# A change to a kernel

A Trainium2 kernel in raw Bass. Each change is traced through the code before it is run; then its result is given, and at the end why.

## The inputs

From the reference program:

~~~python
kernel_name = 'mk_metaformer_d4_conv_nchw256_r4_7f69bf'
~~~

The reference program's inputs, by name, type and shape:

~~~text
x: float32 [16, 64, 16, 16]
L0_conv_memory: float32 [1, 64, 1, 16]
L0_conv_W_qkv: float32 [384, 64]
L0_conv_W_out: float32 [64, 128]
L0_conv_b_out: float32 [64]
L0_conv_ln_g: float32 [64]
L0_conv_ln_b: float32 [64]
L0_ffn_router_w: float32 [8, 64]
L0_ffn_w1: float32 [8, 682, 64]
L0_ffn_w2: float32 [8, 64, 682]
L0_ffn_w3: float32 [8, 682, 64]
L1_conv_q1_w: float32 [32, 32]
L1_conv_q1_b: float32 [32]
L1_conv_q2_w: float32 [32, 32]
L1_conv_q2_b: float32 [32]
L1_conv_k1_w: float32 [32, 32]
L1_conv_k1_b: float32 [32]
L1_conv_k2_w: float32 [32, 32]
L1_conv_k2_b: float32 [32]
L1_conv_v1_w: float32 [32, 32]
L1_conv_v1_b: float32 [32]
L1_conv_v2_w: float32 [32, 32]
L1_conv_v2_b: float32 [32]
L1_conv_proj1_w: float32 [32, 32]
L1_conv_proj1_b: float32 [32]
L1_conv_proj2_w: float32 [32, 32]
L1_conv_proj2_b: float32 [32]
L1_conv_logit_scale: float32 [8, 1, 1]
L1_conv_mlp_w1: float32 [32, 2]
L1_conv_mlp_b1: float32 [32]
L1_conv_mlp_w2: float32 [8, 32]
L1_ffn_gate_w: float32 [64, 8]
L1_ffn_gate_b: float32 [8]
L1_ffn_W1: float32 [8, 64, 128]
L1_ffn_b1: float32 [8, 128]
L1_ffn_W2: float32 [8, 128, 64]
L1_ffn_b2: float32 [8, 64]
L2_conv_W: float32 [64, 64]
L2_conv_bias: float32 [64]
L2_ffn_Wg: float32 [64, 8]
L2_ffn_bg: float32 [8]
L2_ffn_W1: float32 [8, 64, 256]
L2_ffn_b1: float32 [8, 256]
L2_ffn_W2: float32 [8, 256, 64]
L2_ffn_b2: float32 [8, 64]
L3_conv_W: float32 [64, 64, 3, 3]
L3_ffn_router_w: float32 [8, 64]
L3_ffn_w1: float32 [8, 64, 64]
L3_ffn_b1: float32 [8, 64]
L3_ffn_w2: float32 [8, 64, 64]
L3_ffn_b2: float32 [8, 64]
~~~

## The kernel

This version passes the check below. Parts that the changes do not touch are left out, as marked.

~~~python
from contextlib import ExitStack
import numpy as np
import concourse.bass as bass
from concourse import mybir
F32 = mybir.dt.float32
F16 = mybir.dt.float16
BF16 = mybir.dt.bfloat16
ALU = mybir.AluOpType
ACT = mybir.ActivationFunctionType
AX = mybir.AxisListType
P = 128
C = 64
KC = C + 1
B = 16
SIDE = 16
N = SIDE * SIDE
T = B * N
NT = T // P
TPG = 4
GROUPS = NT // TPG
GTOK = TPG * P
BANK = 512
E = 8
# ... lines 24 to 28 left out
H_L0, H_L1, H_L2 = 682, 128, 256
# ... lines 30 to 39 left out
TOKEN_SCALE, WEIGHT_SCALE = 1024.0, 64.0
UNSCALE = 1.0 / (TOKEN_SCALE * WEIGHT_SCALE)
STAGE = 512
# ... lines 43 to 56 left out
    def link(self, ins):
        ins.then_inc(self.sem, 1)
        self.k += 1
        at = self.base + self.k - self.start * self.per
        if self.i is None:
            self.base, self.k = at, 0
        self.eng.wait_ge(self.sem, at if self.i is None else self.i * self.per + at)
def metaformer(nc, x, ident, wt_rank, selector_d, sort_d, rows_d, slots_d, L0, F0, L1, F1, L2, F2, L3, F3, out):
    ctx = ExitStack()
    with ctx:
# ... lines 67 to 70 left out
        ps = ctx.enter_context(nc.psum_tensor("ps", [P, 8, BANK], F32))
# ... lines 72 to 75 left out
        idn16 = sb("idn16", [P, P], F16)
# ... lines 77 to 81 left out
        rt = sb("rt", [P, 6, NT, E])
# ... lines 83 to 85 left out
        w16 = sb("w16", [P, 2, 2 * HIDDEN0], F16)
        w_stage = sb("w_stage", [P, 4 * STAGE])
        w2 = sb("w2", [P, E * TILES0 * C])
        x16 = sb("x16", [P, T], F16)
# ... lines 90 to 95 left out
        router16 = sb("router16", [P, 2, E], F16)
# ... lines 97 to 114 left out
        b_ps, b_act, b_dram = (sem(f"bias_{n}") for n in ("ps", "act", "dram"))
# ... lines 116 to 147 left out
        s_scaled, s_turned = sem("norm_scaled"), sem("norm_turned")
        norms = [0]
        s_high = sem("norm_high")
        x_done = sem("l0_x_done")
        tokens_summed = sem("norm_tokens_summed")
        highs = [0]
        def norm_stage(eps, stacked=False, prepare=None, beside=None):
            hi0 = highs[0]
# ... lines 156 to 159 left out
            halves = [slice(h * NT // 2, (h + 1) * NT // 2) for h in range(2)]
# ... lines 161 to 165 left out
                    def _(sp):
                        load(sp, "x", x_tok[:, :, :], x)
                        for dst, src in ((tab, L1["tab"]), (m1, L1["m1"]), (m2, L1["m2"])):
                            load(sp, "bias", dst, src)
                        load(sp, "const", idn[:, :], ident)
                        load(sp, "const", rank[:, :], wt_rank)
                        load(sp, "f", sel32, selector_d)
                        load_small(sp, F0)
                        for half in range(2):
                            load(sp, "f", qvk_w[half * C:(half + 1) * C, :], L0[0])
                        for dst, src in ((memory, L0[2]), (out_w, L0[1]), (head_mask, L0[3])):
                            load(sp, "f", dst[:, :], src)
                        load(sp, "f", ln_rows[:, :, :], L0[4].unsqueeze(0).broadcast_to((P, 3, C)))
                if prepare is not None:
                    @block.sync
                    def _(sp):
                        prepare_experts(prepare, sp=sp)
                if beside is not None:
                    @block.sync
                    def _(sp):
                        beside.sync(sp)
# ... lines 187 to 259 left out
                def _(pool):
                    if n0 == 0:
                        pool_chain.on(pool).link(nc.gpsimd.memset(neg_half[:, :], -0.5))
                    for h, s in enumerate(halves):
                        pool.wait_ge(s_var, 2 * n0 + h + 1)
                        nc.gpsimd.tensor_tensor(st[:, 3, s], st[:, 2, s],
                                                neg_half[:, :].broadcast_to((P, NT // 2)),
                                                ALU.pow).then_inc(s_rstd, 1)
                    if n0 == 0:
                        nc.gpsimd.memset(gate_parts[:, :, :], 0.0)
                    if beside is not None:
                        beside.gpsimd(pool)
# ... lines 272 to 297 left out
        g_scaled, g_turned, g_high, g_copied = (sem(f"group_norm_{n}") for n in ("scaled", "turned", "high", "copied"))
# ... lines 299 to 359 left out
            def copy(self, act, g):
                act.wait_ge(g_turned, g + (self.n0 + 1))
                if self.stacked:
                    nc.scalar.activation(x16[0:C, self.columns(g)], ps[0:C, self.bank, :], ACT.Copy,
                                         scale=TOKEN_SCALE).then_inc(g_high, 1)
                else:
                    nc.scalar.copy(xn_ch[0:C, self.columns(g)], ps[0:C, self.bank, :]).then_inc(g_copied, 1)
# ... lines 367 to 402 left out
            def copy(self, act, g):
                act.wait_ge(g_turned, g + (self.n0 + 1))
                nc.scalar.activation(x16[0:C, self.columns(g)], self.turned(g), ACT.Copy,
                                     scale=TOKEN_SCALE).then_inc(g_high, 1)
# ... lines 407 to 439 left out
        def linear_attention():
# ... lines 441 to 476 left out
            with nc.Block() as block:
                @block.scalar
                def _(act):
                    c = act_chain.on(act)
                    act.wait_ge(loaded["f"], want["f"])
                    nc.scalar.activation(qvk16[:, 0, :], qvk_w[:, :], ACT.Copy, scale=WEIGHT_SCALE).then_inc(l0_setup, 1)
# ... lines 483 to 638 left out
                def _(dve):
                    c = dve_chain.on(dve)
                    dve.wait_ge(l0_setup, QVK_HIGH)
                    nc.vector.scalar_tensor_tensor(qvk16[:, 1, :], qvk_w[:, :], WEIGHT_SCALE, qvk16[:, 0, :],
                                                   ALU.mult, ALU.subtract).then_inc(qvk_low, 1)
# ... lines 644 to 663 left out
                    def maxima(g):
# ... lines 665 to 673 left out
                        nc.vector.tensor_tensor(q_tok[:, :, :, :], q_ps,
                                                q_st[:, 0, :, :].unsqueeze(3).broadcast_to((P, TPG, HEADS0, DH0)),
                                                ALU.subtract).then_inc(q_shifted, 1)
# ... lines 677 to 694 left out
                    def scaled(g):
# ... lines 696 to 739 left out
        router_ps, exp_in, exp_done = (sem(f"moe_{n}") for n in ("router_ps", "exp_in", "exp_done"))
# ... lines 741 to 744 left out
        at = dict.fromkeys(("phase", "tiles", "acts", "ys", "turns", "gated", "added", "chunks", "small"), 0)
        def load_small(eng, F):
            _, _, w2_d, b1_d, b2_d, router_d, router_b_d = F
            load(eng, "f", w2[:, 0:w2_d.shape[1]], w2_d)
            for half in range(2):
                load(eng, "f", router_w[half * C:(half + 1) * C, :], router_d)
            load(eng, "f", router_b[:, :], router_b_d.broadcast_to((P, E)))
# ... lines 752 to 758 stand in the diff
                for n, (src, _) in enumerate(chunks):
                    m = n0 + n
                    width = src.shape[1]
# ... lines 762 to 768 stand in the diff
                    if only is not None and n != only:
                        continue
# ... lines 771 to 777 stand in the diff
                    if only is not None and n != only:
                        continue
                    m = n0 + n
# ... lines 781 to 787 stand in the diff
            out = []
            for base, w_d in ((0, F[0]), (HIDDEN0, F[1])):
                if w_d is not None:
                    for c in range(0, w_d.shape[1], STAGE):
                        out.append((w_d[:, c:c + STAGE], base + c))
            return out
        routes = [0]
        def route(dve, c, bank, gating):
            dve.wait_ge(router_ps, routes[0] + 1)
            logits, ex = rt[:, 0, :, :], rt[:, 1, :, :]
            hot1, hot2, tmp, rest = (rt[:, n, :, :] for n in (2, 3, 4, 5))
            mx, r1, total, top, inv, inv2 = (rs[:, n, :] for n in range(6))
# ... lines 800 to 807 left out
            nc.vector.tensor_tensor(ex, logits, wide(mx), ALU.subtract).then_inc(exp_in, 1)
# ... lines 809 to 818 left out
            dve.wait_ge(exp_done, routes[0] + 1)
# ... lines 820 to 834 left out
        def half_tables(h):
            s = token_halves[h]
            return [rt[:, n, s, :] for n in range(6)], [rs[:, n, s] for n in range(6)]
        def half_wide(v):
            return v.unsqueeze(2).broadcast_to((P, NT // 2, E))
        half_ranks = rank[:, :].unsqueeze(1).broadcast_to((P, NT // 2, E))
        def half_router(pe, h, bank):
            for t in range(token_halves[h].start, token_halves[h].stop):
                for part in range(2):
                    last = nc.tensor.matmul(ps[:, bank, t * E:(t + 1) * E], x16[:, t * P:(t + 1) * P],
                                            router16[:, part, :], start=(part == 0), stop=(part == 1))
            last.then_inc(router_ps, 1)
        def half_exp(act, h):
            act.wait_ge(exp_in, at["phase"] + h + 1)
            ex = rt[:, 1, token_halves[h], :]
            nc.scalar.activation(ex, ex, ACT.Exp).then_inc(exp_done, 1)
        def half_logits(dve, c, h, bank):
            (logits, ex, *_), (mx, *_) = half_tables(h)
            dve.wait_ge(router_ps, routes[0] + h + 1)
            at_ps = ps[:, bank, h * NT // 2 * E:(h + 1) * NT // 2 * E].rearrange("p (t e) -> p t e", e=E)
            c.link(nc.vector.scalar_tensor_tensor(logits, at_ps, UNSCALE,
                                                  router_b[:, :].unsqueeze(1).broadcast_to((P, NT // 2, E)),
                                                  ALU.mult, ALU.add))
            c.link(nc.vector.tensor_reduce(mx, logits, AX.X, ALU.max))
            nc.vector.tensor_tensor(ex, logits, half_wide(mx), ALU.subtract).then_inc(exp_in, 1)
        def half_hot(c, h, second):
            (logits, _, hot1, hot2, tmp, rest), (mx, r1, *_) = half_tables(h)
            c.link(nc.vector.tensor_tensor(tmp, rest if second else logits, half_wide(mx), ALU.is_equal))
            c.link(nc.vector.tensor_tensor(tmp, tmp, half_ranks, ALU.mult))
            c.link(nc.vector.tensor_reduce(r1, tmp, AX.X, ALU.max))
            c.link(nc.vector.tensor_tensor(hot2 if second else hot1, half_ranks, half_wide(r1), ALU.is_equal))
        def half_rest(c, h):
            (logits, _, hot1, _, _, rest), (mx, *_) = half_tables(h)
            c.link(nc.vector.scalar_tensor_tensor(rest, hot1, -3e38, logits, ALU.mult, ALU.add))
            c.link(nc.vector.tensor_reduce(mx, rest, AX.X, ALU.max))
        def half_sums(dve, c, h):
            (_, ex, hot1, hot2, _, _), (_, _, total, top, _, _) = half_tables(h)
            c.link(nc.vector.tensor_tensor(hot1, hot1, hot2, ALU.add))
            dve.wait_ge(exp_done, routes[0] + h + 1)
# ... lines 874 to 879 stand in the diff
            c.link(nc.vector.tensor_tensor(top, top, inv, ALU.mult))
            c.link(nc.vector.tensor_scalar(top, top, 1e-12, None, ALU.max))
            c.link(nc.vector.reciprocal(inv2, top))
            c.link(nc.vector.tensor_tensor(inv, inv, inv2, ALU.mult))
            c.link(nc.vector.tensor_tensor(hot1, hot1, half_wide(inv), ALU.mult))
        def half_parts(c, h):
            hot1 = rt[:, 2, token_halves[h], :]
            for n, p_at in enumerate(PARTS_AT):
                part = gate_parts[:, token_halves[h], p_at:p_at + E]
                if n == 2:
                    nc.vector.tensor_copy(part, hot1).then_inc(parts_ready, 1)
# ... lines 891 to 899 left out
                    last.then_inc(gates_ps, 1)
# ... lines 901 to 907 stand in the diff
            LOGITS, Y0, Y_RING = 7, 4, 3
            UNROLLED = PPB > 1
            hid = sbl("hid", [P, RING, GTOK])
# ... lines 911 to 917 stand in the diff
            at["turns"] += NP * GROUPS
            at["added"] += 3 * NP * GROUPS
            expert_tile = [(2 * (n // TPP) + n % 2) * tiles_per_expert + n % TPP // 2 for n in range(J)]
            gates = rt[:, 2, :, :]
# ... lines 922 to 935 left out
            def batch_pairs(s, i, behind):
                q = (s - behind) * PPB
                if isinstance(i, int) and not 0 <= i * NP + q < NP * GROUPS:
# ... lines 939 to 942 left out
            def y_before():
# ... lines 944 to 949 stand in the diff
                        step(i, s)
# ... lines 951 to 956 left out
            with nc.Block() as block:
                @block.gpsimd
                def _(pool):
                    with pool.Fori(0, GROUPS) as g:
                        norm.power(pool, g)
# ... lines 962 to 972 stand in the diff
                        if later(count, BATCH):
                            pe.wait_ge(h_act, count + (a0 - BATCH))
                        for part in range(2):
                            last = nc.tensor.matmul(ps[:, n % BATCH, :], w16[:, part, col:col + P], xg,
                                                    start=(part == 0), stop=(part == 1))
# ... lines 978 to 1009 left out
                        up(*tile)
# ... lines 1011 to 1018 stand in the diff
                        nc.scalar.activation(hid[:, n % RING, :], ps[:, n % BATCH, :], func,
# ... lines 1020 to 1026 left out
                    def step(i, s):
# ... lines 1028 to 1030 left out
                            norm.square(act, g)
                        for tile in batch_tiles(s, i, 1):
# ... lines 1033 to 1045 stand in the diff
                        nc.vector.tensor_tensor(
                            gated[:, :, :, :], ps[:, y_bank(p, pair), :].rearrange("p (t a c) -> p t a c", t=TPG, a=2),
# ... lines 1048 to 1050 left out
                        for half in range(2):
                            dve.wait_ge(added, pair * 3 + (m0 - 2 + half))
                            nc.vector.tensor_tensor(xg, xg, gated[:, :, half, :], ALU.add).then_inc(added, 1)
                        dve.wait_ge(added, pair * 3 + m0)
                    def step(i, s):
# ... lines 1056 to 1061 left out
                            norm.scale(dve, g)
                        if (g := group_of(s, i, N_AT)) is not None:
# ... lines 1064 to 1070 stand in the diff
            act_h = sbl("act_h", [P, 4, GTOK])
            hid = sbl("hid", [P, 4, GTOK])
            y_sb = sbl("y_sb", [P, GTOK])
            p0, v0, y0, t0, d0, m0 = at["phase"], at["tiles"], at["ys"], at["turns"], at["gated"], at["added"]
            a0 = at["acts"]
# ... lines 1076 to 1082 left out
            at["tiles"] += J * GROUPS
            at["acts"] += J * GROUPS
            H_BANKS, GATE, YT, Y, LOGITS = 2, 2, 5, 6, 7
# ... lines 1086 to 1112 left out
            with nc.Block() as block:
                @block.tensor
                def _(pe):
                    def hidden(i, k):
# ... lines 1117 to 1119 left out
                        col = tiles[j][0]
# ... lines 1121 to 1137 left out
                    def down(i, k):
# ... lines 1139 to 1150 left out
                        for n in (j - 1, j):
                            half = (n + 1) % 2
# ... lines 1153 to 1199 left out
                def _(dve):
# ... lines 1201 to 1208 left out
                    def step(i, k):
# ... lines 1210 to 1216 left out
                        if (g := group_of(k, i, Y_ADD)) is not None:
# ... lines 1218 to 1221 left out
                            for half in range(2):
                                dve.wait_ge(added, g * 3 + (m0 + half + 1))
                                nc.vector.tensor_tensor(xg, xg, yt[:, :, half, :], ALU.add).then_inc(added, 1)
# ... lines 1225 to 1244 left out
        def cast_small(act, dve, biases):
            n = at["cast"]
            if act is not None:
                act.wait_ge(loaded["f"], want["f"])
                nc.scalar.activation(router16[:, 0, :], router_w[:, :], ACT.Copy, scale=WEIGHT_SCALE).then_inc(s_cast, 1)
# ... lines 1250 to 1261 left out
        def prepare_experts(F, sp=None, act=None, dve=None):
            split_weights(chunks_of(F), (sp, act, dve))
            cast_small(act, dve, F[4].shape[0] == KG)
# ... lines 1265 to 1274 left out
        def routed_experts():
# ... lines 1276 to 1287 left out
            def split_high(act, n):
                act.wait_ge(w_loaded[n % 2], 32 * (n // 2 + 1))
                nc.scalar.activation(w16[:, 0, n * CHUNK0:(n + 1) * CHUNK0],
                                     w_stage[:, n % 2 * CHUNK0:(n % 2 + 1) * CHUNK0], ACT.Copy,
                                     scale=WEIGHT_SCALE).then_inc(w_high_e, 1)
            def split_low(dve, n):
                dve.wait_ge(w_high_e, n + 1)
                nc.vector.scalar_tensor_tensor(w16[:, 1, n * CHUNK0:(n + 1) * CHUNK0],
                                               w_stage[:, n % 2 * CHUNK0:(n % 2 + 1) * CHUNK0], WEIGHT_SCALE,
                                               w16[:, 0, n * CHUNK0:(n + 1) * CHUNK0], ALU.mult,
                                               ALU.subtract).then_inc(w_split, 1)
# ... lines 1299 to 1318 left out
            take = sbl("take", [P, COLS0], mybir.dt.uint32)
# ... lines 1320 to 1346 left out
            n0, hi0 = norms[0], highs[0]
# ... lines 1348 to 1350 left out
            at["tiles"] += NB * 3
# ... lines 1352 to 1354 left out
            halves = [slice(h * NT // 2, (h + 1) * NT // 2) for h in range(2)]
            X16, LOGITS, PREFIX, LIST, SPARE = 0, 4, 5, 6, 7
# ... lines 1357 to 1362 left out
            with nc.Block() as block:
# ... lines 1364 to 1480 left out
                def _(dve):
# ... lines 1482 to 1486 left out
                    def low(q):
                        dve.wait_ge(s_high, hi0 + q + 1)
                        nc.vector.tensor_tensor(xs[:, quarters[q], C:2 * C], xn_tok[:, quarters[q], :],
                                                xs[:, quarters[q], 0:C], ALU.subtract).then_inc(s_routing, 1)
# ... lines 1491 to 1501 left out
                    dve.wait_ge(s_turned, GROUPS * n0 + 4 * 3 + 4)
                    nc.vector.tensor_copy(x16[:, 3 * 8 * P:], ps[:, X16 + 3, :].bitcast(F16)).then_inc(s_copied, 1)
# ... lines 1504 to 1506 left out
                    hot1, hot2, tmp, rest = (rt[:, n, :, :] for n in (2, 3, 4, 5))
                    mx, r1, total, top, inv, inv2 = (rs[:, n, :] for n in range(6))
# ... lines 1509 to 1512 left out
                    nc.vector.tensor_tensor(ex, logits, wide_all(mx), ALU.subtract).then_inc(s_routing, 1)
# ... lines 1514 to 1534 left out
                    own, first, last_, base = (blocks[:, n, :] for n in range(4))
# ... lines 1536 to 1544 left out
                    slot, raw, col = (pos[:, n, :, :] for n in range(3))
# ... lines 1546 to 1573 left out
                    n1, flat, second, free = (found[:, n, :] for n in range(4))
# ... lines 1575 to 1629 left out
                def _(pe):
                    def turn_tokens(q):
                        pe.wait_ge(s_routing, LOW + q + 1)
                        for t in range(8 * q, 8 * q + 8):
                            last = nc.tensor.transpose(ps[:, X16 + q, :].bitcast(F16)[:, t % 8 * P:(t % 8 + 1) * P],
                                                       xs[:, t, :], idn16[:, :])
                        last.then_inc(s_turned, 4)
# ... lines 1637 to 1684 left out
                    def up(b, q, n, e):
# ... lines 1686 to 1689 left out
                        for a in range(2):
                            tail = 2 * n + a == FULL0
                            for w in range(1 if tail else 2):
                                o = ps[:, (H1, H3)[w] + (q + n) % 2, a * BLK:(a + 1) * BLK]
                                col = e * (UP0 * P) + (2 * FULL0 if tail else w * FULL0 + 2 * n + a) * P
# ... lines 1695 to 1733 left out
                    stream(step)
# ... lines 1735 to 1771 stand in the diff
            scale = sbl("scale", [P, 2 * HEADS1])
            qk = sbl("qk", [P, NT, 2 * C])
            vals = sbl("vals", [P, NT, HEADS1, VPAD])
            o_heads = w2[:, 4 * GTOK:5 * GTOK]
            QK_T = B * 8 * P
            flat = w16[:, :, :].rearrange("p a n -> p (a n)")
# ... lines 1778 to 1788 left out
            lows = w_stage[:, 0:2 * GTOK].rearrange("p (q t c) -> p q t c", q=2, t=TPG)
            val_b = rt[:, 0:4, :, :].rearrange("p k t e -> p (k t e)").rearrange(
                "p (q m h v) -> p q m h v", q=2, m=2, v=VPAD)
            nmax = sbl("nmax", [P, RING, 2])
            inv_sum = sbl("inv_sum", [P, 2 * HEADS1])
# ... lines 1794 to 1799 stand in the diff
            qkv_ps, qk_sq, sums, floored = (sem(f"l1_{n}") for n in ("qkv_ps", "qk_sq", "sums", "floored"))
# ... lines 1801 to 1805 left out
            class Beside:
# ... lines 1807 to 1820 left out
                def scalar(self, act):
                    act.wait_ge(setup, 1)
                    nc.scalar.activation(scale_h, scale_h, ACT.Exp).then_inc(rooted, 1)
# ... lines 1824 to 1842 left out
            with nc.Block() as block:
                @block.sync
                def _(sp):
                    sp.wait_ge(t_copied, 1)
                    for b in range(2):
                        fetch_qk(sp, b, b)
                        fetch_vals(sp, b, b)
# ... lines 1850 to 1909 left out
                def _(pool):
                    for g in range(GROUPS):
                        part = parts[g % 2]
                        pool.wait_ge(halved, g + 1)
                        for w, (lo, hi) in enumerate(((1, 2), (2, 1))):
                            nc.gpsimd.tensor_copy(part[:, :, w, :, hi, :], part[:, :, w, :, 0, :])
                            last = nc.gpsimd.tensor_copy(part[:, :, w, :, 3, :], part[:, :, w, :, lo, :])
                        last.then_inc(split, 1)
                @block.vector
                def _(dve):
# ... lines 1920 to 1939 left out
                    def split_parts(g):
                        low, part = lows[:, g % 2, :, :], parts[g % 2]
# ... lines 1942 to 1965 left out
            s_ps, shifted, exped = sem("l1_s_ps"), sem("l1_shifted"), sem("l1_exped")
            pt_ps, pt_dve, pt_act, o_ps = sem("l1_pt_ps"), sem("l1_pt_dve"), sem("l1_pt_act"), sem("l1_o_ps")
            o_ready, ot_ps, ot_copied, out_ps = (sem(f"l1_{n}") for n in ("o_ready", "ot_ps", "ot_copied", "out_ps"))
            heads_copied, view_ps, out_added = sem("l1_heads_copied"), sem("l1_view_ps"), sem("l1_out_added")
            scores_seen = sem("l1_scores_seen")
            UPI = HEADS1
            UNITS = B * UPI
# ... lines 1973 to 1988 left out
            def image(k, i, off):
# ... lines 1990 to 1992 left out
                if isinstance(i, int) and not 0 <= 2 * i + r < B:
                    return None
                return i * 2 + r if not isinstance(i, int) else 2 * i + r
            O_HEADS, O_NORM, O_ADD = 13, 16, 20
# ... lines 1997 to 2003 stand in the diff
                    for k in range(STEP):
                        step(i, k)
                with eng.Fori(first, last) as i:
# ... lines 2007 to 2009 left out
                    step(last, k)
# ... lines 2011 to 2016 stand in the diff
                            fetch_qk(sp, i * 2 + q, q)
                            sp.wait_ge(o_ps, 2 * i + (q - 1))
                            fetch_vals(sp, i * 2 + q, q)
                @block.tensor
                def _(pe):
# ... lines 2022 to 2037 left out
                    def step(i, k):
                        if k % 2:
                            return
                        if (unit := units(k, i, 0)) is not None:
                            pe.wait_ge(shifted, unit[0] + 2)
                        scores(k, i)
                        if units(k, i, -LAG) is not None:
                            for copied in (pt_dve, pt_act):
                                pe.wait_ge(copied, i * (STEP // 2) + ((k - LAG) // 2 + 1))
# ... lines 2047 to 2054 left out
                        if (unit := units(k, i, -LAG)) is not None:
                            n = k - LAG
                            nt, hp, q = unit[1] // 4, unit[1] % 4, n // UPI % 2
                            if unit[1] == 0:
                                pe.wait_ge(val_fetched[q], (i + n // STEP) * 16 + 16)
                                if (b := image(k, i, 2 * UPI + LAG)) is not None:
                                    pe.wait_ge(out_added, b + 1)
                            for m in range(2):
                                for u in range(2):
                                    for a in range(2):
                                        r = VPAD * (2 * u + a)
                                        col = (2 * nt + hp // 2) * P
# ... lines 2067 to 2088 left out
                        if (b := image(k, i, O_PROJ)) is not None:
                            q = (k - O_PROJ) // UPI % 2
                            pe.wait_ge(ot_copied, b + 1)
                            for j in range(2):
# ... lines 2093 to 2101 stand in the diff
                        if (unit := units(k, i, 0)) is not None:
                            act.wait_ge(shifted, unit[0] + 1)
                            for a in range(2):
                                last = nc.scalar.activation(prob[k % RING][:, a, :], prob[k % RING][:, a, :], ACT.Exp,
                                                            bias=nmax[:, k % RING, a:a + 1], scale=-1.0)
                            last.then_inc(exped, 1)
                        if (unit := units(k, i, -2)) is not None and k % 2:
                            act.wait_ge(pt_ps, unit[0] + 1)
                            nc.scalar.copy(prob_t[:, (k - 2) % 4, :], ps[:, 4 + k % 2, :]).then_inc(pt_act, 1)
# ... lines 2111 to 2113 left out
                        if (b := image(k, i, O_SQUARE)) is not None:
                            act.wait_ge(s_centred, b + (norm0 + 1))
                            if not isinstance(b, int) or b >= 2:
# ... lines 2117 to 2123 stand in the diff
                    for b in range(B):
                        tiles = slice(2 * b, 2 * b + 2)
                        pool.wait_ge(s_var, norm0 + b + 1)
                        c.link(nc.gpsimd.tensor_tensor(st[:, 3, tiles], st[:, 2, tiles],
                                                       neg_half[:, :].broadcast_to((P, 2)), ALU.pow))
# ... lines 2129 to 2136 stand in the diff
                    def step(i, k):
                        if (unit := units(k, i, 0)) is not None:
# ... lines 2139 to 2148 left out
                            last.then_inc(shifted, 1)
                        if (unit := units(k, i, -5)) is not None and k % 2:
                            dve.wait_ge(pt_ps, unit[0] + 1)
                            nc.vector.tensor_copy(prob_t[:, (k - 5) % 4, :], ps[:, 4, :]).then_inc(pt_dve, 1)
# ... lines 2153 to 2156 left out
                        if (b := image(k, i, O_NORM)) is not None:
                            view = o_view((k - O_NORM) // UPI % 2)
                            dve.wait_ge(view_ps, b + 1)
                            nc.vector.reciprocal(inv_sum[:, :], view[:, :, DH1]).then_inc(sums_inverted, 1)
# ... lines 2161 to 2164 left out
                        if (b := image(k, i, O_ADD)) is not None:
                            dve.wait_ge(out_ps, b + 1)
                            xb = x_tok[:, bass.ds(b * 2, 2), :]
                            nc.vector.tensor_tensor(xb, xb, o_out((k - O_ADD) // UPI % 2), ALU.add).then_inc(out_added, 1)
                        if (b := image(k, i, O_CENTRE)) is not None:
                            tiles = bass.ds(b * 2, 2)
                            dve.wait_ge(out_added, b + 1)
# ... lines 2172 to 2177 left out
                        if (b := image(k, i, O_VARIANCE)) is not None:
                            tiles = bass.ds(b * 2, 2)
                            dve.wait_ge(s_squared, b + (norm0 + 1))
                            nc.vector.tensor_reduce(st[:, 1, tiles], tok_sq[:, (k - O_VARIANCE) // UPI % 2, :, :],
                                                    AX.X, ALU.add).then_inc(tokens_summed, 1)
# ... lines 2183 to 2189 stand in the diff
        def similarity():
# ... lines 2191 to 2198 left out
            inv = sbl("inv_norms", [P, TPG, N])
# ... lines 2200 to 2210 left out
            with nc.Block() as block:
                @block.sync
                def _(sp):
                    load(sp, "maps", map_w[:, :], L2)
                    load_small(sp, F2)
                    prepare_experts(F2, sp=sp)
                @block.gpsimd
                def _(pool):
                    def double(g):
                        nc.gpsimd.tensor_copy(x_two[C:P, g % 2, :],
                                              xn_ch[0:C, g * GTOK:(g + 1) * GTOK]).then_inc(x_doubled, 1)
                    double(0)
                    double(1)
                    for s in range(STEPS):
                        if s + 2 < GROUPS:
                            pool.wait_ge(dot_ps, s + 1)
                            if s >= 3:
                                norm.powered(pool, s - 3)
                            double(s + 2)
                        if 0 <= s - 2 < GROUPS:
                            pool.wait_ge(x_doubled, min(s + 3, GROUPS))
                            norm.power(pool, s - 2)
# ... lines 2233 to 2348 left out
                def _(dve):
                    c = dve_chain.on(dve)
                    nc.vector.memset(ones[:, :], 1.0).then_inc(inverted, 1)
                    def invert(n):
# ... lines 2353 to 2356 left out
                        nc.vector.reciprocal(inv_sq[:, tiles], inv_sq[:, tiles]).then_inc(inverted, 1)
# ... lines 2358 to 2412 left out
        def convolution():
# ... lines 2414 to 2426 left out
            LOGITS = 7
# ... lines 2428 to 2435 left out
                def _(sp):
                    load(sp, "maps", cw[:, :, :], L3)
                    load_small(sp, F3)
                    prepare_experts(F3, sp=sp)
                @block.gpsimd
                def _(pool):
                    pool.wait_ge(cleared, 1)
                    fill(nc.gpsimd.tensor_copy, 0, 0, 1).then_inc(filled_pool, 1)
                    for s in range(STEPS):
                        if s + 1 < GROUPS:
                            if s >= 1:
                                pool.wait_ge(o_ps, n0 + s)
                            if s >= 3:
                                norm.powered(pool, s - 3)
                            fill(nc.gpsimd.tensor_copy, s + 1, (s + 1) % 2, 1).then_inc(filled_pool, 1)
                        if 0 <= s - 2 < GROUPS:
                            pool.wait_ge(filled_pool, min(s + 2, GROUPS))
                            norm.power(pool, s - 2)
# ... lines 2454 to 2556 left out
        def stage(fn):
            with ExitStack() as s:
                local.append(s)
                stages[0] += 1
                fn()
                local.pop()
        norm_stage(1e-6, stacked=True)
# ... lines 2564 to 2571 stand in the diff
        stage(lambda: experts(pair_tiles, ACT.Gelu, F3))
        with nc.Block() as block:
            @block.sync
            def _(sp):
                sp.dma_start(out, x_tok[:, :, :]).then_inc(stored, 16)
                sp.wait_ge(stored, 16)
                for key, s in loaded.items():
                    if want[key]:
                        sp.wait_ge(s, want[key])
# ... lines 2581 to 2594 left out
    before = (np.arange(E)[:, None] > np.arange(E)[None]).astype(f).reshape(1, -1)
# ... lines 2596 to 2687 left out
~~~

## The check

Each version is built for the chip and then run in the instruction-level simulator with its race detector on. The run must end, and the outputs must be finite and agree with the reference within bounds. A version can fail by a data race, a semaphore race, a deadlock, NaN or inf, wrong values, a read of memory that it has not written, or a refusal by the build. The simulator fills memory that was never written with NaN and refuses most reads of bytes that still belong to an earlier tile.

## Change 1, to the kernel above

~~~diff
--- before.py
+++ after.py
@@ -752,7 +752,7 @@
             if b1_d is not None:
                 load(eng, "f", b1_col[:, 0:b1_d.shape[1]], b1_d)
                 load(eng, "f", b2_rows[:, :] if b2_d.shape[0] == KG else b2_col[:, :], b2_d)
-        def split_weights(chunks, engines, only=None):
+        def split_weights(chunks, engines, only=None, staged=w_stage):
             sp, act, dve = engines
             n0 = at["chunks"]
             if sp is not None:
@@ -762,7 +762,7 @@
                     if m >= 4:
                         sp.wait_ge(w_split, 2 * GROUPS + m - 3)
                     for half in range(2):
-                        sp.dma_start(w_stage[half * C:(half + 1) * C, m % 4 * STAGE:m % 4 * STAGE + width],
+                        sp.dma_start(staged[half * C:(half + 1) * C, m % 4 * STAGE:m % 4 * STAGE + width],
                                      src).then_inc(w_loaded[m % 4], 16)
             if act is not None:
                 for n, (src, col) in enumerate(chunks):
@@ -771,7 +771,7 @@
                     m = n0 + n
                     width = src.shape[1]
                     act.wait_ge(w_loaded[m % 4], 32 * (m // 4 + 1 + (GROUPS if m % 4 < 2 else 0)))
-                    nc.scalar.activation(w16[:, 0, col:col + width], w_stage[:, m % 4 * STAGE:m % 4 * STAGE + width],
+                    nc.scalar.activation(w16[:, 0, col:col + width], staged[:, m % 4 * STAGE:m % 4 * STAGE + width],
                                          ACT.Copy, scale=WEIGHT_SCALE).then_inc(w_high, 1)
             if dve is not None:
                 for n, (src, col) in enumerate(chunks):
@@ -781,7 +781,7 @@
                     width = src.shape[1]
                     dve.wait_ge(w_high, m + 1)
                     nc.vector.scalar_tensor_tensor(w16[:, 1, col:col + width],
-                                                   w_stage[:, m % 4 * STAGE:m % 4 * STAGE + width], WEIGHT_SCALE,
+                                                   staged[:, m % 4 * STAGE:m % 4 * STAGE + width], WEIGHT_SCALE,
                                                    w16[:, 0, col:col + width], ALU.mult,
                                                    ALU.subtract).then_inc(w_split, 1)
         def chunks_of(F):
@@ -874,6 +874,10 @@
             c.link(nc.vector.tensor_tensor(hot1, hot1, ex, ALU.mult))
             c.link(nc.vector.tensor_reduce(total, ex, AX.X, ALU.add))
             c.link(nc.vector.tensor_reduce(top, hot1, AX.X, ALU.add))
+        def half_gating(c, h, gating):
+            (_, _, hot1, _, _, _), (_, _, total, top, inv, _) = half_tables(h)
+            c.link(nc.vector.reciprocal(inv, top if gating == "two" else total))
+            c.link(nc.vector.tensor_tensor(hot1, hot1, half_wide(inv), ALU.mult))
         def half_floor(c, h):
             (_, _, hot1, _, _, _), (_, _, total, top, inv, inv2) = half_tables(h)
             c.link(nc.vector.reciprocal(inv, total))
@@ -901,7 +905,7 @@
         def half_gates(h, n, bank):
             q = 2 * h + n
             return gate_t[:, q * 2 * GTOK:(q + 1) * 2 * GTOK], ps[0:KG, bank, :].bitcast(BF16)
-        def late_experts(tiles_per_expert, func, gating, F, norm):
+        def late_experts(tiles_per_expert, func, gating, F, norm, halves=False):
             TPP, NP = 2 * tiles_per_expert, E // 2
             J, BATCH, RING = TPP * NP, 4, 8
             STEPS, PPB = J // BATCH, BATCH // TPP
@@ -911,7 +915,7 @@
             y_sb = sbl("y_sb", [P, 2, GTOK])
             gated = sbl("gated", [P, TPG, 2, C])
             p0, v0, a0, y0, t0, m0 = at["phase"], at["tiles"], at["acts"], at["ys"], at["turns"], at["added"]
-            at["phase"] += 1
+            at["phase"] += 0 if halves else 1
             at["tiles"] += J * GROUPS
             at["acts"] += J * GROUPS
             at["ys"] += NP * GROUPS
@@ -944,6 +948,8 @@
                 return Y_RING if UNROLLED else 2
             def later(count, n):
                 return not isinstance(count, int) or count > n
+            def first(i, s, group, at_s):
+                return isinstance(i, int) and (i, s) == (group, at_s)
             def run(eng, step):
                 for i in range(GROUPS - 1 if UNROLLED else DEPTH):
                     for s in range(STEPS):
@@ -962,11 +968,12 @@
                         norm.keep(pool, g)
                 @block.tensor
                 def _(pe):
-                    for t in range(NT):
-                        for part in range(2):
-                            last = nc.tensor.matmul(ps[:, LOGITS, t * E:(t + 1) * E], x16[:, t * P:(t + 1) * P],
-                                                    router16[:, part, :], start=(part == 0), stop=(part == 1))
-                    last.then_inc(router_ps, 1)
+                    if not halves:
+                        for t in range(NT):
+                            for part in range(2):
+                                last = nc.tensor.matmul(ps[:, LOGITS, t * E:(t + 1) * E], x16[:, t * P:(t + 1) * P],
+                                                        router16[:, part, :], start=(part == 0), stop=(part == 1))
+                        last.then_inc(router_ps, 1)
                     def up(n, count, g):
                         col = expert_tile[n] * P
                         xg = x16[:, bass.ds(g * GTOK, GTOK)]
@@ -1011,8 +1018,9 @@
                     run(pe, step)
                 @block.scalar
                 def _(act):
-                    act.wait_ge(exp_in, p0 + 1)
-                    nc.scalar.activation(rt[:, 1, :, :], rt[:, 1, :, :], ACT.Exp).then_inc(exp_done, 1)
+                    if not halves:
+                        act.wait_ge(exp_in, p0 + 1)
+                        nc.scalar.activation(rt[:, 1, :, :], rt[:, 1, :, :], ACT.Exp).then_inc(exp_done, 1)
                     def hidden(n, count, g):
                         act.wait_ge(h_ps, count + v0)
                         b = expert_tile[n]
@@ -1033,13 +1041,19 @@
                             hidden(*tile)
                         if (g := group_of(s, i, N_AT + 2)) is not None:
                             norm.copy(act, g)
+                        if halves and first(i, s, 1, 0):
+                            half_exp(act, 1)
                     for tile in batch_tiles(-1, 0, 1):
                         hidden(*tile)
                     run(act, step)
                 @block.vector
                 def _(dve):
                     c = dve_chain.on(dve)
-                    route(dve, c, LOGITS, gating)
+                    if halves:
+                        half_logits(dve, c, 1, LOGITS)
+                        half_hot(c, 1, second=False)
+                    else:
+                        route(dve, c, LOGITS, gating)
                     def add(p, pair, g):
                         tiles = bass.ds(g * TPG, TPG)
                         dve.wait_ge(yt_ps, pair + t0)
@@ -1064,7 +1078,16 @@
                             norm.sum(dve, g)
                             norm.mean(dve, g)
                             norm.centre(dve, g)
+                        if halves and first(i, s, 0, 1):
+                            half_rest(c, 1)
+                            half_hot(c, 1, second=True)
+                        if halves and first(i, s, 1, 1):
+                            half_sums(dve, c, 1)
+                            half_gating(c, 1, gating)
                     run(dve, step)
+                    if halves:
+                        at["phase"] += 2
+                        routes[0] += 2
         def experts(tiles, func, F):
             J = len(tiles)
             assert J % 4 == 0
@@ -1735,37 +1758,6 @@
         xs_at = B * 8 * P
         xs_halves = w16[:, :, :].rearrange("p a n -> p (a n)")[:, xs_at:xs_at + NT * 2 * C].rearrange(
             "p (t c) -> p t c", t=NT)
-        def turned_tokens(F):
-            n0 = norms[0]
-            norms[0] += 1
-            X16 = 0
-            def take(copy, n):
-                copy(x16[:, n * 8 * P:(n + 1) * 8 * P], ps[:, X16 + n, :].bitcast(F16))
-            with nc.Block() as block:
-                @block.sync
-                def _(sp):
-                    prepare_experts(F, sp=sp)
-                @block.tensor
-                def _(pe):
-                    for t in range(NT):
-                        last = nc.tensor.transpose(ps[:, X16 + t // 8, :].bitcast(F16)[:, t % 8 * P:(t % 8 + 1) * P],
-                                                   xs_halves[:, t, :], idn16[:, :])
-                        if t % 8 == 7:
-                            last.then_inc(s_turned, 2)
-                @block.scalar
-                def _(act):
-                    for n in (0, 2):
-                        act.wait_ge(s_turned, GROUPS * n0 + 2 * n + 2)
-                        take(nc.scalar.copy, n)
-                    prepare_experts(F, act=act)
-                @block.vector
-                def _(dve):
-                    for n in (1, 3):
-                        dve.wait_ge(s_turned, GROUPS * n0 + 2 * n + 2)
-                        take(nc.vector.tensor_copy, n)
-                    prepare_experts(F, dve=dve)
-            at["chunks"] += len(chunks_of(F))
-            at["cast"] += 1
         def attention():
             qkv_w = sbl("qkv_w", [KC, 3 * C])
             proj_w = sbl("proj_w", [KC, C])
@@ -1794,6 +1786,9 @@
             o_tok = sbl("o_tok", [P, 2, HEADS1, DH1])
             room = flat[:, QK_T + NT * 2 * C:].bitcast(F32)
             centred = xs_halves.bitcast(F32)
+            staged = qk[:, 0:16, :].rearrange("p t c -> p (t c)")
+            hi0 = highs[0]
+            highs[0] += 4
             tok_sq = room[:, 0:4 * C].rearrange("p (q t c) -> p q t c", q=2, t=2)
             scaled = room[:, 4 * C:6 * C].rearrange("p (t c) -> p t c", t=2)
             o_ch = w2[0:KC, 5 * GTOK:5 * GTOK + N]
@@ -1997,7 +1992,22 @@
             O_VIEW, O_TURN, O_PROJ = 10, 12, 14
             O_COPY = 16
             O_CENTRE, O_SQUARE, O_VARIANCE = 22, 23, 26
+            n_turned = GROUPS * norms[0]
             norm0 = 2 * norms[0]
+            norms[0] += 1
+            EARLY, LATE = 4, 7
+            def tail(i, k, at_k):
+                return isinstance(i, int) and (i, k) == (B // 2 - 1, at_k)
+            def turn_tokens(pe, tiles):
+                pe.wait_ge(s_scaled, norm0 + tiles.stop // 2)
+                for t in range(tiles.start, tiles.stop):
+                    last = nc.tensor.transpose(ps[:, t // 8, :].bitcast(F16)[:, t % 8 * P:(t % 8 + 1) * P],
+                                               xs_halves[:, t, :], idn16[:, :])
+                if tiles.stop % 8 == 0:
+                    last.then_inc(s_turned, 2)
+            def take_tokens(act, n):
+                act.wait_ge(s_turned, n_turned + 2 * n + 2)
+                nc.scalar.copy(x16[:, n * 8 * P:(n + 1) * 8 * P], ps[:, n, :].bitcast(F16)).then_inc(s_high, 1)
             def stream(eng, step, first=1):
                 last = B // 2 - 1
                 for i in range(first):
@@ -2011,6 +2021,7 @@
             with nc.Block() as block:
                 @block.sync
                 def _(sp):
+                    split_weights(chunks_of(F1), (sp, None, None), staged=staged)
                     with sp.Fori(1, B // 2) as i:
                         for q in range(2):
                             sp.wait_ge(s_ps, i * STEP + (q * UPI - UPI))
@@ -2093,9 +2104,26 @@
                                 last = nc.tensor.matmul(o_out(q)[:, j, :], o_ch[:, j * P:(j + 1) * P],
                                                         proj_w[:, :], start=True, stop=True)
                             last.then_inc(out_ps, 1)
+                        if tail(i, k, 14):
+                            pe.wait_ge(shifted, UNITS)
+                            turn_tokens(pe, slice(0, 8))
+                        if tail(i, k, 16):
+                            turn_tokens(pe, slice(8, 16))
+                        if tail(i, k, 20):
+                            pe.wait_ge(s_high, hi0 + 2)
+                            for copied in (pt_dve, pt_act):
+                                pe.wait_ge(copied, UNITS // 2)
+                            half_router(pe, 0, EARLY)
+                        if tail(i, k, 22):
+                            turn_tokens(pe, slice(16, 24))
+                            turn_tokens(pe, slice(24, 30))
                     for k in range(-AHEAD, 0, 2):
                         scores(k, 0)
                     stream(pe, step)
+                    pe.wait_ge(out_added, B)
+                    turn_tokens(pe, slice(30, 32))
+                    pe.wait_ge(s_high, hi0 + 4)
+                    half_router(pe, 1, LATE)
                 @block.scalar
                 def _(act):
                     def step(i, k):
@@ -2117,7 +2145,18 @@
                                 act.wait_ge(tokens_summed, b * 2 - 2)
                             nc.scalar.activation(tok_sq[:, (k - O_SQUARE) // UPI % 2, :, :],
                                                  centred[:, bass.ds(b * 2, 2), :], ACT.Square).then_inc(s_squared, 1)
+                        if isinstance(i, int) and (i, k) == (1, 0):
+                            cast_small(act, None, False)
+                        for n, at_k in enumerate((17, 19, 26)):
+                            if tail(i, k, at_k):
+                                take_tokens(act, n)
+                        for n, at_k in enumerate((18, 20)):
+                            if tail(i, k, at_k):
+                                split_weights(chunks_of(F1), (None, act, None), only=n, staged=staged)
+                        if tail(i, k, 25):
+                            half_exp(act, 0)
                     stream(act, step, first=2)
+                    take_tokens(act, 3)
                 @block.gpsimd
                 def _(pool):
                     c = pool_chain.on(pool)
@@ -2129,8 +2168,9 @@
                         c.link(nc.gpsimd.tensor_tensor(scaled, centred[:, tiles, :],
                                                        st[:, 3, tiles].unsqueeze(2).broadcast_to((P, 2, C)), ALU.mult))
                         c.link(nc.gpsimd.tensor_copy(xs_halves[:, tiles, 0:C], scaled))
-                        c.link(nc.gpsimd.tensor_tensor(xs_halves[:, tiles, C:2 * C], scaled, xs_halves[:, tiles, 0:C],
-                                                       ALU.subtract))
+                        nc.gpsimd.tensor_tensor(xs_halves[:, tiles, C:2 * C], scaled, xs_halves[:, tiles, 0:C],
+                                                ALU.subtract).then_inc(s_scaled, 1)
+                        pool.wait_ge(s_scaled, norm0 + b + 1)
                 @block.vector
                 def _(dve):
                     c = dve_chain.on(dve)
@@ -2183,7 +2223,25 @@
                             dve.wait_ge(tokens_summed, b * 2 + 2)
                             nc.vector.tensor_scalar(st[:, 2, tiles], st[:, 1, tiles], TOKEN_SCALE ** -2 / C,
                                                     1e-5 * TOKEN_SCALE ** -2, ALU.mult, ALU.add).then_inc(s_var, 1)
+                        if isinstance(i, int) and (i, k) == (1, 0):
+                            cast_small(None, dve, False)
+                        for n, at_k in enumerate((21, 24)):
+                            if tail(i, k, at_k):
+                                split_weights(chunks_of(F1), (None, None, dve), only=n, staged=staged)
+                        if tail(i, k, 22):
+                            half_logits(dve, c, 0, EARLY)
+                        if tail(i, k, 23):
+                            half_hot(c, 0, second=False)
+                        if tail(i, k, 25):
+                            half_rest(c, 0)
+                        if tail(i, k, 27):
+                            half_hot(c, 0, second=True)
+                        if tail(i, k, 29):
+                            half_sums(dve, c, 0)
+                            half_gating(c, 0, "all")
                     stream(dve, step, first=2)
+            at["chunks"] += len(chunks_of(F1))
+            at["cast"] += 1
         image_o_ps, image_o_copied, image_ot_ps, image_added = (
             sem(f"image_{n}") for n in ("o_ps", "o_copied", "ot_ps", "added"))
         images = dict(convolution=GROUPS, added=0)
@@ -2564,8 +2622,7 @@
         stage(linear_attention)
         stage(routed_experts)
         stage(attention)
-        turned_tokens(F1)
-        stage(lambda: late_experts(H_L1 // P, ACT.Gelu, "all", F1, GroupNorm(1e-6, False, 7)))
+        stage(lambda: late_experts(H_L1 // P, ACT.Gelu, "all", F1, GroupNorm(1e-6, False, 7), halves=True))
         stage(similarity)
         stage(lambda: late_experts(H_L2 // P, ACT.Gelu, "two", F2, GroupNorm(1e-6, False, 7)))
         stage(convolution)
~~~

### Trace

1. Hunks in order.
 - `split_weights` gains `staged=w_stage`; its DMA, ACT and DVE operands use it.
 - `half_gating` is new: planes of `rt`, `rs`.
 - `late_experts` gains `halves`. It skips the full router, exp and `route`. It adds half-1 work on `rt`, bank 7, `router_ps`, `exp_in`, `exp_done`, and defers `phase` and `routes`.
 - `turned_tokens` is removed with its block, `s_turned` waits, counters and `prepare_experts`.
 - `attention` gains `staged` (a view of `qk`), `hi0`, `n_turned`, `tail`, `turn_tokens` and `take_tokens`.
 - Its SP, PE, ACT, Pool and DVE streams gain prefetch, transposes into banks 0 to 3, router halves in banks 4 and 7, weight splits and half-0 routing.
 - The top level passes `halves=True`.

2. Staging size: `qk` is `[P, 32, 128]`; `qk[:, 0:16, :]` has 2048 columns, equal to `4 * STAGE`. `H_L1` 128 times `E` 8 gives 1024 columns if `F1[1]` is absent, so two chunks, matching the two `at_k` entries for ACT and DVE. Is `qk` still live in the second block? It was filled in the first block, and its later users, if any, are left out; no printed second-block line reads it. Nothing shown fails.

3. The splits write `w16[:, 0, 0:1024]`, which is `flat` 0 to 1023, the transposes of image 0 if each image takes 8*128 columns under `QK_T = B * 8 * P`. ACT does this at i=7, k=18 and 20, after `act.wait_ge(shifted, unit[0] + 1)` for unit 127 at k=15. The scores of image 0 lie far behind. The low half begins at `2 * HIDDEN0`, likely in an image before the last pair. Closed as far as printed.

4. Geometry of the tail. `nt, hp = unit[1] // 4, unit[1] % 4` with two token tiles gives 8 units per image, so UPI is 8 and STEP is 16. `UNITS = B * UPI` is 128. In the last trip i=7, units 112 to 127 are k=0 to 15, and `image(k, 7, off)` yields image 14 at k=off and image 15 at k=off+8.
 - PE: view 18, turn 20, projection 22 for image 15.
 - DVE: `O_NORM` 24, `O_ADD` 28, `O_CENTRE` 30, variance 34.
 - ACT: `O_COPY` 24, if that stage sits on ACT.

5. PE `tail` at k=14: `pe.wait_ge(shifted, UNITS)` needs DVE step 15. Scores run ahead in pairs, `range(-AHEAD, 0, 2)`, and by k=14 every unit has been scored. Banks 0 and 1 are free once DVE has shifted them, since the ACT exp works on `prob`. `turn_tokens(0..8)` needs `s_scaled` norm0+4, long met. ACT takes it at 17. No cycle here.

6. PE `tail` at k=16 transposes tiles 8 to 15, needing eight images scaled; the variance of image 7 lies trips back. ACT takes bank 1 at 19. ACT's `take_tokens` raises `s_high` to hi0+2. Fine.

7. PE `tail` at k=20: `pe.wait_ge(s_high, hi0 + 2)`, then `pt_dve` and `pt_act` at 64, then `half_router(pe, 0, EARLY)` into bank 4. The last `pt_dve` comes at DVE k=19 (`units(k, i, -5)`, unit 14 of the trip). These waits are met before DVE step 22. Bank 4 is then free. `half_router` is the only printed raise of `router_ps` in this stage before the block's final tail.

8. What does PE do earlier in the same step 20? `image(20, 7, O_TURN)` with `O_TURN` = 12 is image 15. The new tail code stands after the `O_PROJ` branch, at the end of `step`, so the turn of image 15 is issued first. The branch itself is among lines left out, but its input is the normalised `o_tok` of image 15, announced by `o_ready`. The normalising begins in DVE's `if (b := image(k, i, O_NORM))`, with `dve.wait_ge(view_ps, b + 1)` and the `reciprocal` of the sums. For image 15 that is DVE k=24. A correct turn on PE k=20 must therefore wait on DVE k=24.

9. Check that this spacing is legal in the passing code. Image 14: PE k=12 waits on DVE k=16. In a trip before the last, DVE step 16 needs the scores of unit 16; in the last there is none. With four score banks 0 to 3, PE waits for `shifted` of units k and k+1, then `scores(k, i)` refills those banks with units k+4 and k+5. At PE k=12 of a trip before the last, units 16 and 17 are scored ahead of the turn. `pt_ps` demanded at DVE k=15 is for unit 10, transposed by PE earlier. DVE can reach 16 while PE sits at 12, so the old stream runs, with PE step k lagging DVE step k+4.

10. Now the new DVE steps. At i=7, k=22: `half_logits(dve, c, 0, EARLY)` begins `dve.wait_ge(router_ps, routes[0] + h + 1)`, the first half's count. Does anything already hold that count? `routes[0]` counts previous routings against `router_ps`, so the value needs a fresh increment. That comes only from PE's `tail` at k=20, behind the turn of image 15. DVE sits at 22 and issues its instructions in order, so the normalise at 24 never runs. PE sits at 20 in the turn. Cycle: DVE 22 waits for `router_ps`; PE 20 waits for `o_ready` 16; `o_ready` 16 comes from DVE 24.

11. Could other data release PE? Image 15's view is done at PE k=18, but the reciprocal that uses it is on DVE at 24. The `for n, at_k in enumerate((21, 24))` splits precede or accompany this and release nothing. Even without the turn's hidden wait, `O_PROJ` at k=22 waits on `ot_copied`, but that comes after the tail of step 20, so the turn is the link that decides.

12. Remaining places. PE k=22 `turn_tokens(24..30)` needs image 14's scaling from DVE 26, after PE has issued image 15's projection; no cycle by itself. The end: `out_added` B, tiles 30 and 31, `half_router(1, LATE)` in bank 7, ordered after all adds. Half-0 results write `rt` planes 0 to 5, while `val_b` occupies planes 0 to 3 for two image slots; the PE readers precede `router_ps`. Half 1 in `late_experts`: `half_exp` waits on `exp_in` phase+2, raised by `half_logits(1)`. `half_sums` at (1, 1) precedes groups 4 to 7 using gates of tiles 16 on. Pool's last scaling increment is followed by its own wait, keeping `scaled` safe.

13. Weighing: the space, staging and bank reuse show no failure in the printed lines. The one finding holds on every schedule, since both queues are in program order: DVE's half-0 logits stand before the normalising that PE's router half depends on. The `O_TURN` wait is unseen but follows from its operand. The forecast is a hang in the last trip of the attention stream.

Verdict before the run: it deadlocks (chance of passing: 14 in 100).

### Result

The version deadlocked.

~~~text
DeadlockException: Deadlock detected!
simulate(): machine quiescent with 19 timeline(s) still parked — deadlock:
  core 0 I-13496: parked on SemWait { wait: SyncWait { sync_type: semaphore, id: 232, ant_name: Some("l1_o_ready"), wait_mode: sem_ge_imm, wait_value: Some(16), wait_reg: None }, receive_overhead_ns: 12 }
  core 0 I-13967: parked on SemWait { wait: SyncWait { sync_type: semaphore, id: 233, ant_name: Some("l1_ot_ps"), wait_mode: sem_ge_imm, wait_value: Some(16), wait_reg: None }, receive_overhead_ns: 8 }
  core 0 I-14106: parked on SemWait { wait: SyncWait { sync_type: semaphore, id: 122, ant_name: Some("norm_var"), wait_mode: sem_ge_imm, wait_value: Some(23), wait_reg: None }, receive_overhead_ns: 35 }
  core 0 I-14755: parked on SemWait { wait: SyncWait { sync_type: semaphore, id: 138, ant_name: Some("moe_router_ps"), wait_mode: sem_ge_imm, wait_value: Some(1), wait_reg: None }, receive_overhead_ns: 7 }
[cut]
~~~

## Trying a fix

Steps 8 and 10 hold. The Tensor queue is parked on `l1_o_ready` 16, at the turn of image 15 in its step 20; the Vector queue is parked on `moe_router_ps` 1, the first line of `half_logits` in its step 22. `l1_ot_ps` 16 and `norm_var` 23 follow. The repair must issue `half_router` before that turn.

~~~diff
--- before.py
+++ after.py
@@ -2110,5 +2110,5 @@
                         if tail(i, k, 16):
                             turn_tokens(pe, slice(8, 16))
-                        if tail(i, k, 20):
+                        if tail(i, k, 18):
                             pe.wait_ge(s_high, hi0 + 2)
                             for copied in (pt_dve, pt_act):
~~~

At the end of PE step 18 the router half needs ACT step 19 and DVE step 19, and the view of image 15 ahead of it needs DVE step 21 (`O_HEADS`), all before DVE step 22, so `router_ps` no longer depends on `o_ready` 16. The view of image 15 in that step implies its last products are issued, so bank 4 and `val_b` are likely free. The left-out turn should not use bank 4, since it already ran beside the transposes there. Hidden faults in the staging or the second half remain the main risk. Chance of passing: 77 in 100.

The patched version passed the check.

The run confirms that `half_router` at step 18 ends the hang; the patched version was not run on a chip. It is a cure: the queue order alone changes, and no part of the change is given up. Two corrections: the wait is the second line of `half_logits`, and "must issue" is too strong, since moving `half_logits` behind the normalising would likely also serve. Bank 4 being spared by the turn was a guess at left-out lines.

## Why change 1 failed

Each engine's queue is in program order, so a wait also holds back everything behind it. The rule is broken when a producer stands behind a wait whose answer stands behind the consumer. Before the change no router wait stood in this stream: the logits came in a later block, after the stream had drained. A chip would hang too: the code gives a circular semaphore wait, and the Trainium skill (Debugging Trainium Hangs) lists unsatisfiable waits as a hang cause.

The trace in hindsight. The forecast was right, and steps 8 and 10 decided it. The message, which names no engine, bears out the unseen wait that step 8 inferred from the operand, because the turn's lines are left out. The line that raises `l1_o_ready` is left out too, so that it follows the normalising at DVE step 24 remains an inference, which the passing patch fits. Step 9 (four score banks ahead) and step 3 (size of the low half against `HIDDEN0`) rest on left-out lines or a guess. The patched version shows that `staged` in `qk`, the early writes to `w16`, the `rt` planes and the half-1 work in `late_experts` do not fail the check. No second fault showed.

To carry over. When work is added to in-order engine streams that run at different step offsets, place each new wait against the producer's step: check that nothing ahead of the producer on its queue waits, directly or through another engine, for something that the waiting engine issues after its new wait, especially in the last trip.
